# A change to a kernel

A Trainium2 kernel in raw Bass. Each change is traced through the code before it is run; then its result is given, and at the end why.

## The inputs

The reference program's inputs, by name, type and shape:

~~~text
L0_attn_x: float32 [2, 1024, 256]
L0_attn_Wqk: float32 [256, 256]
L0_attn_bqk: float32 [256]
L0_attn_Wv: float32 [256, 256]
L0_attn_bv: float32 [256]
L0_attn_Wu: float32 [256, 256]
L0_attn_bu: float32 [256]
L0_attn_Wo: float32 [256, 256]
L0_attn_bo: float32 [256]
L0_attn_ln_g: float32 [256]
L0_attn_ln_b: float32 [256]
L0_ffn_gate_w: float32 [8, 256]
L0_ffn_w1: float32 [8, 512, 256]
L0_ffn_w2: float32 [8, 256, 512]
L0_ffn_w3: float32 [8, 512, 256]
~~~

## The kernel

This version passes the check below. Parts that the changes do not touch are left out, as marked.

~~~python
import math
from contextlib import ExitStack
import concourse.bass as bass
from concourse import mybir
F32 = mybir.dt.float32
F16 = mybir.dt.float16
I32 = mybir.dt.int32
ALU = mybir.AluOpType
ACT = mybir.ActivationFunctionType
AX = mybir.AxisListType
P = 128
D = 256
KD = D // P
TOKENS = 2048
BATCHES = 2
TT = TOKENS // P
TB = TT // BATCHES
NP = TT // 2
HD = 16
E = 8
I = 512
IC = I // P
TOPK = 2
ST = TOPK * TOKENS // P + E - 1
PADS = ST - TOPK * TOKENS // P
WCOLS = 2 * KD * I + IC * D
W1, W3, W2 = 0, KD * I, 2 * KD * I
ROW = D + 2
AC = E + 4 * D
GATE, WU, WQ, WO = 0, E, E + D, E + 3 * D
SCALE = 64.0
K_SCALE = SCALE
V_SCALE = 2.0 * SCALE
KV_SCALE = 1.0 / K_SCALE
EPS = 1e-5
BIG = 1e30
CH = 4
XM = CH + (TT - CH) // 2
DVE_TURNED = (5, 9, 13)
DVE_LO = 13
POOL_COLS = W2 * 3 // 4
NEWTON = 3
ROUTE_WORDS = 3 * TT * E + 2 * TOPK * TT * E + 6 * TT + TOPK * TT + E * TT + 5 * E + E * E \
    + ST * (E - 1) + ST + PADS * E + PADS
RSQRT_OPS = 2 + 3 * NEWTON
def build(nc, x, wattn, wexp, params, bias_rows, out):
    ctx = ExitStack()
    with ctx:
        def sb(name, shape, dt=F32):
            return ctx.enter_context(nc.sbuf_tensor(name, shape, dt))
        def psum(name):
            return ctx.enter_context(nc.psum_tensor(name, [P, 512], F32))
        def sem(name):
            return ctx.enter_context(nc.semaphore(name))
        def view(base, start, shape, dt=F32):
            n = 1
            for s in shape:
                n *= s
            words = n if dt != F16 else n // 2
            v = base[:, start:start + words]
            if dt != F32:
# ... lines 62 to 67 left out
        regions = sb("regions", [P, (E + 2) * WCOLS])
# ... lines 69 to 89 left out
        before = sb("before", [P, E, E])
        step128 = sb("step128", [P, TT])
        tile_no = sb("tile_no", [P, ST])
        pad_no = sb("pad_no", [P, PADS])
        stats = sb("stats", [P, TT, 6])
# ... lines 95 to 101 left out
        padslot = sb("padslot", [P, PADS], I32)
        tile_expert = sb("tile_expert", [P, ST], I32)
        kv16 = sb("kv16", [P, BATCHES, 2, KD * P], F16)
        kvm = sb("kvm", [P, KD, P])
        log_scale = sb("log_scale", [P, 1])
# ... lines 107 to 134 left out
        slots = nc.dram_tensor("slots", [ST * P, ROW], F32, kind="Internal").ap()
# ... lines 136 to 185 left out
        kl_ready = sem("kl_ready")
        kT_done = sem("kT_done")
        kv_mm = sem("kv_mm")
        kvm_ready = sem("kvm_ready")
        kv_hi = sem("kv_hi")
        kv_ready = sem("kv_ready")
        xg_loaded = [sem(f"xg_loaded{r}") for r in range(4)]
        meta_loaded = [sem(f"meta_loaded{r}") for r in range(4)]
        hT_done = [sem(f"hT_done{r}") for r in range(2)]
        a_done = sem("a_done")
        b_done = sem("b_done")
        s_ready = sem("s_ready")
        h_ready = sem("h_ready")
        hh_ready = sem("hh_ready")
        hl_ready = sem("hl_ready")
        y_done = sem("y_done")
        y_ready = sem("y_ready")
        y_added = sem("y_added")
        u_done = sem("u_done")
        uT_ready = sem("uT_ready")
        gates_ready = sem("gates_ready")
        o_done = sem("o_done")
        c_stats = sem("c_stats")
        c_mv = sem("c_mv")
        c_rstd = sem("c_rstd")
        n_ready = sem("n_ready")
        nh_ready = sem("nh_ready")
        nl_ready = sem("nl_ready")
        nT_done = sem("nT_done")
        yT_ready = sem("yT_ready")
        z_ready = sem("z_ready")
        zh_ready = sem("zh_ready")
        zl_ready = sem("zl_ready")
        f_done = sem("f_done")
        fin_ready = sem("fin_ready")
        fin_added = sem("fin_added")
        held = sem("held")
        def wait(eng, semaphore, value):
            if not (isinstance(value, int) and value <= 0):
                eng.wait_ge(semaphore, value)
        def is_first(s):
            return isinstance(s, int) and s == 0
        def hold(eng, semaphore, value):
            eng.wait_ge(semaphore, value)
            eng.sem_inc(held, 1)
        x_tiles = x.rearrange("(t p) d -> p t d", p=P)
        out_pairs = out[0:TOKENS, :].rearrange("(i j p) d -> p i j d", j=2, p=P)
        slot_tiles = slots.rearrange("(s p) c -> p s c", p=P)
        slots16 = slots.bitcast(F16).rearrange("(s p) c -> s p c", p=P)
        xrow16 = xrow[:, :, 0:D].bitcast(F16)
        STEPS = [(2, NP // BATCHES + 1, 0), (NP // BATCHES + 1, NP + 1, 1)]
        TAIL = range(4 * (NP + 1), ST)
        block = ctx.enter_context(nc.Block())
        @block.sync
        def _(sp):
            sp.dma_start(view(area, 0, [CH, D]), x_tiles[:, 0:CH, :]).then_inc(x_first, 16)
            sp.dma_start(qv_bias[:], bias_rows[0:2 * D].partition_broadcast(2)).then_inc(qv_bias_loaded, 16)
            sp.dma_start(view(area, CH * D, [XM - CH, D]), x_tiles[:, CH:XM, :]).then_inc(x_mid, 16)
            sp.dma_start(view(area, XM * D, [TT - XM, D]), x_tiles[:, XM:TT, :]).then_inc(x_last, 16)
            sp.dma_start(attn32, wattn).then_inc(attn_loaded, 16)
            sp.dma_start(par[:], params).then_inc(bias_loaded, 16)
            sp.dma_start(o_bias[:], bias_rows[2 * D:3 * D].partition_broadcast(P)).then_inc(bias_loaded, 16)
            def load_expert(e):
                sp.dma_start(regions[:, (e + 2) * WCOLS:(e + 3) * WCOLS], wexp[e]).then_inc(raw_loaded[e], 16)
            for e in range(E - 1):
                load_expert(e)
            sp.wait_ge(attn_lo, 1 + KD)
            load_expert(E - 1)
            def transpose_k(g):
                sp.wait_ge(kl_ready, CH * (g + 1))
                sp.dma_start_transpose(kT[:, CH * g:CH * (g + 1), :, :].rearrange("p t c i -> p (t c) i"),
                                       krow[:, :, :].rearrange("p t d -> p (t d)")).then_inc(kT_done, 16)
            transpose_k(0)
            transpose_k(1)
            sp.dma_start(out[0:TOKENS, :], x).then_inc(base_written, 16)
            sp.wait_ge(consts_ready, 1)
            sp.dma_start(out[TOKENS:TOKENS + P, :], padrow[:, 0:D]).then_inc(base_written, 16)
            transpose_k(2)
            for g in range(TT // CH):
                sp.wait_ge(scattered1[g], 16 * CH)
            sp.wait_ge(pads_scattered, 16 * PADS)
            sp.wait_ge(scattered2, 16 * TT)
            sp.wait_ge(w_lo, E - 2)
            def load_x(t, r, first=False):
                if not first:
                    hold(sp, b_done, t - 3)
                sp.dma_start_transpose(
                    xg[r], slots16[bass.ds(t, 1), :, 0:2 * D].rearrange("a p c -> (a p) c")
                ).then_inc(xg_loaded[r], 16)
            def slot_step(t, r, first=False, more=True):
                r2 = r % 2
                hold(sp, hl_ready, t + 1)
                if not (first and r < 2):
                    hold(sp, y_done, t - 1)
                sp.dma_start_transpose(hT[r2], h16[r2][:, :, :].rearrange("p h i -> p (h i)")
                                       ).then_inc(hT_done[r2], 16)
                if more:
                    load_x(t + 3, (r + 3) % 4, first and r == 0)
                if not first:
                    hold(sp, y_added, 16 * (t - 3))
                sp.dma_start(meta[r], slot_tiles[:, bass.ds(t, 1), D:ROW].rearrange("p a c -> p (a c)")
                             ).then_inc(meta_loaded[r], 16)
            for r in range(3):
                load_x(r, r, True)
            transpose_k(3)
            for r in range(4):
                slot_step(r, r, first=True)
            with sp.Fori(1, NP + 1) as s:
                for r in range(4):
                    slot_step(4 * s + r, r)
            for t in TAIL:
                slot_step(t, t % 4, more=t + 3 < ST)
            sp.wait_ge(y_added, 16 * ST)
            sp.wait_ge(fin_added, 16 * NP)
        @block.gpsimd
        def _(pool):
            g = nc.gpsimd
            g.memset(ident[:], 0.0).then_inc(pool_const, 1)
            g.memset(strict[:], 1.0).then_inc(pool_const, 1)
            g.memset(kv_mask[:], KV_SCALE / (K_SCALE * V_SCALE)).then_inc(pool_const, 1)
            g.memset(before[:], 1.0).then_inc(pool_const, 1)
            g.memset(padrow[:], 0.0).then_inc(pool_const, 1)
            g.memset(ones[:], 1.0).then_inc(pool_const, 1)
            g.iota(rev[:], pattern=[[-1, E]], base=E, channel_multiplier=0,
                   allow_small_or_imprecise_dtypes=True).then_inc(pool_const, 1)
            g.iota(step128[:], pattern=[[P, TT]], base=0, channel_multiplier=0,
                   allow_small_or_imprecise_dtypes=True).then_inc(pool_const, 1)
            g.iota(tile_no[:], pattern=[[1, ST]], base=0, channel_multiplier=0,
                   allow_small_or_imprecise_dtypes=True).then_inc(pool_const, 1)
            g.iota(pad_no[:], pattern=[[P, PADS]], base=0, channel_multiplier=1,
                   allow_small_or_imprecise_dtypes=True).then_inc(pool_const, 1)
            g.iota(xrow[:, :, D:D + 1].bitcast(I32), pattern=[[P, TT], [0, 1]], base=0,
                   channel_multiplier=1).then_inc(pool_const, 1)
            g.iota(row_no[:], pattern=[[0, 1]], base=0, channel_multiplier=1,
                   allow_small_or_imprecise_dtypes=True).then_inc(pool_const, 1)
            pool.wait_ge(pool_const, 12)
            g.affine_select(out=ident[:], in_=ident[:], compare_op=ALU.not_equal, fill=1.0, base=0,
                            pattern=[[-1, P]], channel_multiplier=1).then_inc(pool_const, 1)
            g.affine_select(out=strict[:], in_=strict[:], compare_op=ALU.is_gt, fill=0.0, base=0,
                            pattern=[[1, P]], channel_multiplier=-1).then_inc(pool_const, 1)
            g.affine_select(out=before[:], in_=before[:], compare_op=ALU.is_gt, fill=0.0, base=0,
                            pattern=[[1, E], [-1, E]], channel_multiplier=0).then_inc(pool_const, 1)
            blocks = kv_mask[:, :].rearrange("p (g d) -> p g d", d=HD)
            g.affine_select(out=blocks, in_=blocks, compare_op=ALU.is_ge, fill=0.0, base=0,
                            pattern=[[-HD, P // HD], [0, HD]], channel_multiplier=1).then_inc(pool_const, 1)
            g.iota(padrow[:, D:D + 1].bitcast(I32), pattern=[[0, 1]], base=TOKENS,
                   channel_multiplier=1).then_inc(pool_const, 1)
            pool.wait_ge(pool_const, 17)
            g.affine_select(out=blocks, in_=blocks, compare_op=ALU.is_ge, fill=0.0, base=HD - 1,
                            pattern=[[HD, P // HD], [0, HD]], channel_multiplier=-1).then_inc(consts_ready, 1)
            pool.wait_ge(qv_bias_loaded, 16)
            g.tensor_scalar(qv_bias[:, 0:D], qv_bias[:, 0:D], SCALE, SCALE, ALU.mult, ALU.add
                            ).then_inc(bias_scaled, 1)
            g.tensor_scalar(qv_bias[:, D:2 * D], qv_bias[:, D:2 * D], SCALE, None, ALU.mult
                            ).then_inc(bias_scaled, 1)
            for t in range(DVE_LO):
                pool.wait_ge(xh_ready, t + 1)
                g.tensor_tensor(xrow16[:, t, D:2 * D], xn32[:, t, :], xrow16[:, t, 0:D],
                                ALU.subtract).then_inc(xl_ready, 1)
            pool.wait_ge(bias_hi, 1)
            g.tensor_scalar(qv_bias32[:], qv_bias16[:], row_no[:, 0:1], None, ALU.mult).then_inc(bias_lo, 1)
            pool.wait_ge(bias_lo, 1)
            g.tensor_tensor(qv_bias16[:], qv_bias[:], qv_bias32[:], ALU.subtract).then_inc(bias_lo, 1)
            pool.wait_ge(w_scaled, 1)
            g.tensor_tensor(w16[:, 0, 1, 0:POOL_COLS], regions[:, 2 * WCOLS:2 * WCOLS + POOL_COLS],
                            w16[:, 0, 0, 0:POOL_COLS], ALU.subtract).then_inc(w_lo_pool, 1)
            def scatter(index, row):
                return g.indirect_dma_start(slots, bass.IndirectOffsetOnAxis(ap=index, axis=0), row, None)
            pool.wait_ge(slot_ready, 1)
            pool.wait_ge(xl_ready, DVE_LO)
            pool.wait_ge(xl_dve, TT - DVE_LO)
            pool.wait_ge(gate_ready, 2)
            for t in range(TT):
                scatter(slot[:, 0, t:t + 1], xrow[:, t, :]).then_inc(scattered1[t // CH], 16)
            pool.wait_ge(slot_ready, 2)
            for c in range(PADS):
                scatter(padslot[:, c:c + 1], padrow[:]).then_inc(pads_scattered, 16)
            for c in range(TT // CH):
                pool.wait_ge(gate2_placed, c + 1)
                for t in range(CH * c, CH * (c + 1)):
                    scatter(slot[:, 1, t:t + 1], xrow[:, t, :]).then_inc(scattered2, 16)
            def add_expert(t, r, r2):
                hold(pool, y_ready, t + 1)
                g.indirect_dma_start(out, bass.IndirectOffsetOnAxis(ap=meta[r][:, 0:1].bitcast(I32), axis=0),
                                     ysb[r2], None, compute_op=ALU.add).then_inc(y_added, 16)
                pool.wait_ge(y_added, 16 * (t + 1))
            def add_attention(p):
                hold(pool, fin_ready, p + 1)
                g.dma_start(out_pairs[:, bass.ds(p, 1), :, :].rearrange("p a j d -> p (a j) d"), fin,
                            accum_op=ALU.add).then_inc(fin_added, 16)
                pool.wait_ge(fin_added, 16 * (p + 1))
            def step(s):
                add_expert(4 * s, 0, 0)
                add_expert(4 * s + 1, 1, 1)
                if not is_first(s):
                    add_attention(s - 1)
                add_expert(4 * s + 2, 2, 0)
                add_expert(4 * s + 3, 3, 1)
            pool.wait_ge(base_written, 32)
            step(0)
            step(1)
            for lo, hi, b in STEPS:
                with pool.Fori(lo, hi) as s:
                    step(s)
            for t in TAIL:
                add_expert(t, t % 4, t % 2)
        @block.scalar
        def _(act):
            a = nc.scalar
            act.wait_ge(log_scale_set, 1)
            a.activation(warm[:], log_scale[:], ACT.Exp).then_inc(warm_done, 1)
            act.wait_ge(bias_scaled, 2)
            a.activation(qv_bias16[:], qv_bias[:], ACT.Copy).then_inc(bias_hi, 1)
            def x_hi(t):
                act.wait_ge(xn_ready, t + 1)
                a.activation(xrow16[:, t, 0:D], xn32[:, t, :], ACT.Copy).then_inc(xh_ready, 1)
            def xT_out(t):
                act.wait_ge(x_turned, t + 1)
                a.activation(xT[:, t, :, :].rearrange("p c i -> p (c i)"), ps_x[t % CH][:],
                             ACT.Copy).then_inc(xT_act, 1)
            act.wait_ge(shift_ready, 1)
            for t in range(CH):
                a.activation(xn32[:, t, :], view(area, t * D, [D]), ACT.Identity, bias=shift[:, t:t + 1],
                             scale=rstd[:, t:t + 1]).then_inc(xn_ready, 1)
                x_hi(t)
            for t in range(CH):
                xT_out(t)
            act.wait_ge(attn_loaded, 16)
            a.activation(wa16[:, 0, :], attn32, ACT.Copy, scale=SCALE).then_inc(attn_hi, 1)
            x_hi(CH)
            x_hi(CH + 1)
            x_hi(CH + 2)
            for t in range(CH, TT):
                for more in (2 * t - 1, 2 * t):
                    if more < TT:
                        x_hi(more)
                if t not in DVE_TURNED:
                    xT_out(t)
            def raw(e):
                return regions[:, (e + 2) * WCOLS:(e + 3) * WCOLS]
            def hi(e):
                act.wait_ge(raw_loaded[e], 16)
                a.activation(w16[:, e, 0, :], raw(e), ACT.Copy, scale=SCALE).then_inc(w_hi, 1)
            hi(0)
            act.wait_ge(w_hi, 1)
            part = raw(0)[:, 0:POOL_COLS]
            a.activation(part, part, ACT.Copy, scale=SCALE).then_inc(w_scaled, 1)
            act.wait_ge(gap_ready, 1)
            a.activation(gate2[:], gap_in[:], ACT.Exp, scale=1.0 / SCALE).then_inc(gexp_ready, 1)
            hi(1)
            def exps(i):
                for r in range(CH):
                    t = CH * i + r
                    act.wait_ge(qv_done, t + 1)
                    if i > 0:
                        act.wait_ge(kl_ready, t + 1 - CH)
                        act.wait_ge(kv_mm, t + 1 - CH)
                    a.activation(kv32[r][:, 0:D], ps_qv[r][:, 0:D], ACT.Exp, bias=log_scale[:, 0:1],
                                 scale=1.0 / SCALE).then_inc(exps_ready, 1)
                    a.activation(kv32[r][:, D:2 * D], ps_qv[r][:, D:2 * D], ACT.Tanh, scale=0.5 / SCALE
                                 ).then_inc(exps_ready, 1)
            def halves(i, tiles=range(CH)):
                if i > 0:
                    act.wait_ge(kT_done, 16 * i)
                for r in tiles:
                    t = CH * i + r
                    act.wait_ge(kv32_ready, 2 * (t + 1))
                    a.activation(krow[:, r, 0:D], kv32[r][:, 0:D], ACT.Copy, bias=-SCALE
                                 ).then_inc(kh_ready, 1)
                    a.activation(kv32[r][:, 0:D], kv32[r][:, 0:D], ACT.Copy, bias=-SCALE
                                 ).then_inc(kh_ready, 1)
            def kv_halves(b):
                act.wait_ge(kvm_ready, 2 * (b + 1))
                a.activation(kv16[:, b, 0, :], kvm[:, :, :].rearrange("p c d -> p (c d)"), ACT.Copy
                             ).then_inc(kv_hi, 1)
            def u_out(p):
                act.wait_ge(u_done, p + 1)
                if p == 0:
                    act.wait_ge(bias_loaded, 32)
                for c in range(KD):
                    a.activation(uT[:, (p * KD + c) * 2 * P:(p * KD + c + 1) * 2 * P],
                                 ps_u[p % 2][:, c * 2 * P:(c + 1) * 2 * P], ACT.Identity,
                                 bias=par[:, 0, c:c + 1], scale=1.0 / SCALE).then_inc(uT_ready, 1)
# ... lines 469 to 489 left out
            act.wait_ge(w_lo, 4)
            hi(6)
            u_out(4)
            u_out(5)
            exps(3)
            act.wait_ge(w_lo, 5)
            hi(7)
            halves(3)
            u_out(6)
            u_out(7)
            a.activation(warm[:], log_scale[:], ACT.Silu).then_inc(warm_done, 1)
            kv_halves(1)
            def silu(t, r2):
                act.wait_ge(a_done, t + 1)
                wait(act, h_ready, t - 1)
                a.activation(s32[r2], ps_a[r2][:], ACT.Silu, scale=1.0 / SCALE).then_inc(s_ready, 1)
            def h_hi(t, r2, visit2):
                act.wait_ge(h_ready, t + 1)
                wait(act, hT_done[r2], 16 * visit2)
                a.activation(h16[r2][:, 0, :], h32[r2], ACT.Copy).then_inc(hh_ready, 1)
            def y_out(t, r, r2, visit):
                act.wait_ge(y_done, t + 1)
                act.wait_ge(meta_loaded[r], 16 * (visit + 1))
                wait(act, y_added, 16 * (t - 1))
                a.activation(ysb[r2], ps_y[r2][:, 0:D], ACT.Copy, scale=meta[r][:, 1:2]
                             ).then_inc(y_ready, 1)
            def u_gates(p):
                pair = uT[:, bass.ds(p * KD * 2 * P, KD * 2 * P)]
                if is_first(p):
                    act.wait_ge(uT_ready, KD * NP)
                a.activation(pair, pair, ACT.Silu).then_inc(gates_ready, 1)
            def n_hi(p):
                act.wait_ge(n_ready, 2 * (p + 1))
                if is_first(p):
                    act.wait_ge(kT_done, 16 * (TT // CH))
                wait(act, nT_done, p)
                a.activation(n16[:, :, 0:D], n32, ACT.Copy).then_inc(nh_ready, 1)
            def y_norm(p):
                act.wait_ge(nT_done, p + 1)
                wait(act, z_ready, p)
                for c in range(KD):
                    a.activation(yT[:, c, :], ps_c0[:, c * 2 * P:(c + 1) * 2 * P], ACT.Identity,
                                 bias=par[:, 2, c:c + 1], scale=par[:, 1, c:c + 1]).then_inc(yT_ready, 1)
            def z_hi(p):
                act.wait_ge(z_ready, p + 1)
                wait(act, f_done, p)
                a.activation(z16[:, 0, :], z32, ACT.Copy).then_inc(zh_ready, 1)
            def step(s, b):
                t = 4 * s
                p = None if is_first(s) else s - 1
                silu(t, 0)
                h_hi(t, 0, 2 * s)
                if p is not None:
                    u_gates(p)
                    y_out(t - 2, 2, 0, s - 1)
                silu(t + 1, 1)
                if p is not None:
                    n_hi(p)
                h_hi(t + 1, 1, 2 * s)
                if p is not None:
                    y_out(t - 1, 3, 1, s - 1)
                silu(t + 2, 0)
                h_hi(t + 2, 0, 2 * s + 1)
                y_out(t, 0, 0, s)
                if p is not None:
                    y_norm(p)
                    z_hi(p)
                silu(t + 3, 1)
                h_hi(t + 3, 1, 2 * s + 1)
                y_out(t + 1, 1, 1, s)
            act.wait_ge(w_lo, E - 1)
            step(0, 0)
            step(1, 0)
            for lo, hi, b in STEPS:
                with act.Fori(lo, hi) as s:
                    step(s, b)
            for t in TAIL:
                silu(t, t % 2)
                h_hi(t, t % 2, t // 2)
                y_out(t - 2, (t - 2) % 4, t % 2, (t - 2) // 4)
            for t in range(ST - 2, ST):
                y_out(t, t % 4, t % 2, t // 4)
        @block.vector
        def _(dve):
            v = nc.vector
            v.memset(log_scale[:], math.log(SCALE) - 1.0).then_inc(log_scale_set, 1)
            def rsqrt(y, var, ve, sq, eps, done, call):
                n = [RSQRT_OPS * call]
                def link(instruction):
                    n[0] = n[0] + 1
                    instruction.then_inc(done, 1)
                    dve.wait_ge(done, n[0])
                link(v.tensor_scalar(ve, var, eps, None, ALU.add))
                link(v.tensor_scalar(y.bitcast(I32), ve.bitcast(I32), -0.5, float(0x5f3759df),
                                     ALU.mult, ALU.add))
                for _ in range(NEWTON):
                    link(v.tensor_tensor(sq, y, y, ALU.mult))
                    link(v.scalar_tensor_tensor(sq, sq, -0.5, ve, ALU.mult, ALU.mult))
                    link(v.scalar_tensor_tensor(y, sq, 1.5, y, ALU.add, ALU.mult))
            def norm(t0, n, call):
                for t in range(t0, t0 + n):
                    if t == CH:
                        dve.wait_ge(x_mid, 16)
                    if t == XM:
                        dve.wait_ge(x_last, 16)
                    v.bn_stats(stats[:, t, :], area[:, t * D:(t + 1) * D]).then_inc(st_done, 1)
                for t in range(t0, t0 + n):
                    dve.wait_ge(st_done, t + 1)
                    v.bn_aggr(mv[:, t, :], stats[:, t, :]).then_inc(mv_done, 1)
                dve.wait_ge(mv_done, t0 + n)
                rsqrt(rstd[:, t0:t0 + n], mv[:, t0:t0 + n, 1:2].rearrange("p t a -> p (t a)"),
                      newton[:, 0, t0:t0 + n], newton[:, 1, t0:t0 + n], EPS, rstd_done, call)
                v.scalar_tensor_tensor(shift[:, t0:t0 + n], mv[:, t0:t0 + n, 0:1].rearrange("p t a -> p (t a)"),
                                       -1.0, rstd[:, t0:t0 + n], ALU.mult, ALU.mult).then_inc(shift_ready, 1)
            def rows(t0, n):
                for t in range(t0, t0 + n):
                    v.tensor_scalar(xn32[:, t, :], area[:, t * D:(t + 1) * D], rstd[:, t:t + 1], shift[:, t:t + 1],
                                    ALU.mult, ALU.add).then_inc(xn_ready, 1)
            def attn_part(chunks, c0, c1):
                def cols(u):
                    return u.rearrange("p (k c) -> p k c", c=AC)[:, chunks, c0:c1]
                v.scalar_tensor_tensor(cols(wa16[:, 1, :]), cols(attn32), SCALE, cols(wa16[:, 0, :]),
                                       ALU.mult, ALU.subtract).then_inc(attn_lo, 1)
            def x_lo_dve(t):
                dve.wait_ge(xh_ready, t + 1)
                v.tensor_tensor(xrow16[:, t, D:2 * D], xn32[:, t, :], xrow16[:, t, 0:D],
                                ALU.subtract).then_inc(xl_dve, 1)
            def xT_out_dve(t):
                dve.wait_ge(x_turned, t + 1)
                v.tensor_copy(xT[:, t, :, :].rearrange("p c i -> p (c i)"), ps_x[t % CH][:]
                              ).then_inc(xT_dve, 1)
# ... lines 621 to 633 left out
            def expert_lo(e):
                dve.wait_ge(w_hi, e + 1)
                v.scalar_tensor_tensor(w16[:, e, 1, :], regions[:, (e + 2) * WCOLS:(e + 3) * WCOLS], SCALE,
                                       w16[:, e, 0, :], ALU.mult, ALU.subtract).then_inc(w_lo, 1)
            def k_map(t):
                r = t % CH
                dve.wait_ge(exps_ready, 2 * t + 2)
                v.scalar_tensor_tensor(kv32[r][:, 0:D], kv32[r][:, 0:D], SCALE, ps_qv[r][:, 0:D],
                                       ALU.min, ALU.max).then_inc(kv32_ready, 1)
            def v_map(t):
                r = t % CH
                dve.wait_ge(exps_ready, 2 * t + 2)
                v.scalar_tensor_tensor(kv32[r][:, D:2 * D], kv32[r][:, D:2 * D], 1.0,
                                       ps_qv[r][:, D:2 * D], ALU.add, ALU.mult).then_inc(kv32_ready, 1)
            def kv_maps(i):
                for t in range(CH * i, CH * (i + 1)):
                    k_map(t)
                    v_map(t)
            at = [TT * D - ROUTE_WORDS]
            def tmp(shape):
                n = 1
                for s in shape:
                    n *= s
                at[0] += n
                return view(area, at[0] - n, shape)
            count = [0]
            def chain(instruction, meanwhile=None, t=0):
                count[0] += 1
                instruction.then_inc(route_step, 1)
                if meanwhile:
                    meanwhile(t)
                dve.wait_ge(route_step, count[0])
# ... lines 666 to 672 left out
            sums = tmp([E, E])
            expf = tmp([ST, E - 1])
            expn = tmp([ST])
            padf = tmp([PADS, E])
            padn = tmp([PADS])
            def per_tile(u):
                return u.unsqueeze(2).broadcast_to([P, TT, E])
            def per_expert(u):
                return u.unsqueeze(1).broadcast_to([P, TT, E])
# ... lines 682 to 697 left out
            def first_expert_rest(_):
                dve.wait_ge(w_hi, 1)
                v.scalar_tensor_tensor(w16[:, 0, 1, POOL_COLS:WCOLS],
                                       regions[:, 2 * WCOLS + POOL_COLS:3 * WCOLS], SCALE,
                                       w16[:, 0, 0, POOL_COLS:WCOLS], ALU.mult, ALU.subtract
                                       ).then_inc(w_lo_0, 1)
# ... lines 704 to 733 left out
            chain(v.tensor_tensor(end, base, tiles, ALU.add), k_map, 2)
            chain(v.tensor_tensor(expf, end[:, 0:E - 1].unsqueeze(1).broadcast_to([P, ST, E - 1]),
                                  tile_no[:].unsqueeze(2).broadcast_to([P, ST, E - 1]), ALU.is_le), v_map, 2)
            chain(v.tensor_reduce(expn, expf, AX.X, ALU.add), k_map, 3)
            v.tensor_copy(tile_expert[:], expn).then_inc(slot_ready, 1)
            def k_lo(i):
                for r in range(CH):
                    t = CH * i + r
                    dve.wait_ge(kh_ready, 2 * (t + 1))
                    v.tensor_tensor(krow[:, r, D:2 * D], kv32[r][:, 0:D], krow[:, r, 0:D],
                                    ALU.subtract).then_inc(kl_ready, 1)
            def kv_blocks(b):
                dve.wait_ge(kv_mm, TB * (b + 1))
                if b > 0:
                    dve.wait_ge(kv_ready, b)
                for c in range(KD):
                    v.tensor_tensor(kvm[:, c, :], ps_kv[c][:, 0:P], kv_mask[:], ALU.mult
                                    ).then_inc(kvm_ready, 1)
            def kv_lo(b):
                dve.wait_ge(kv_hi, b + 1)
                v.tensor_tensor(kv16[:, b, 1, :], kvm[:, :, :].rearrange("p c d -> p (c d)"),
                                kv16[:, b, 0, :], ALU.subtract).then_inc(kv_ready, 1)
            def second_gates(c):
                dve.wait_ge(scattered1[c], 16 * CH)
                v.tensor_copy(xrow[:, CH * c:CH * (c + 1), D + 1:D + 2],
                              gate2[:, CH * c:CH * (c + 1)].unsqueeze(2)).then_inc(gate2_placed, 1)
# ... lines 760 to 777 left out
            expert_lo(7)
            k_lo(3)
            kv_blocks(1)
            kv_lo(1)
            def h_mul(t, r2):
                dve.wait_ge(b_done, t + 1)
                dve.wait_ge(s_ready, t + 1)
                wait(dve, hh_ready, t - 1)
                v.scalar_tensor_tensor(h32[r2], ps_b[r2][:], 1.0 / SCALE, s32[r2],
                                       ALU.mult, ALU.mult).then_inc(h_ready, 1)
            def h_lo(t, r2):
                dve.wait_ge(hh_ready, t + 1)
                v.tensor_tensor(h16[r2][:, 1, :], h32[r2], h16[r2][:, 0, :], ALU.subtract
                                ).then_inc(hl_ready, 1)
            def center(p):
                dve.wait_ge(o_done, p + 1)
                if is_first(p):
                    dve.wait_ge(kT_done, 16 * (TT // CH))
                for j in range(2):
                    v.bn_stats(stats2[:, j, :], ps_c1[:, j * D:(j + 1) * D]).then_inc(c_stats, 1)
                for j in range(2):
                    hold(dve, c_stats, 2 * p + j + 1)
                    v.bn_aggr(mv2[:, j, :], stats2[:, j, :]).then_inc(c_mv, 1)
                dve.wait_ge(c_mv, 2 * p + 2)
                rsqrt(rstd2, mv2[:, :, 1:2].rearrange("p t a -> p (t a)"), newton[:, 0, 0:2],
                      newton[:, 1, 0:2], EPS, c_rstd, p)
                for j in range(2):
                    v.tensor_scalar(n32[:, j, :], ps_c1[:, j * D:(j + 1) * D], mv2[:, j, 0:1],
                                    rstd2[:, j:j + 1], ALU.subtract, ALU.mult).then_inc(n_ready, 1)
            def n_lo(p):
                dve.wait_ge(nh_ready, p + 1)
                v.tensor_tensor(n16[:, :, D:2 * D], n32, n16[:, :, 0:D], ALU.subtract
                                ).then_inc(nl_ready, 1)
            def z_mul(p):
                dve.wait_ge(yT_ready, 2 * (p + 1))
                dve.wait_ge(gates_ready, p + 1)
                v.tensor_tensor(z32, yT[:, :, :].rearrange("p c t -> p (c t)"),
                                uT[:, bass.ds(p * KD * 2 * P, KD * 2 * P)], ALU.mult).then_inc(z_ready, 1)
            def z_lo(p):
                dve.wait_ge(zh_ready, p + 1)
                v.tensor_tensor(z16[:, 1, :], z32, z16[:, 0, :], ALU.subtract).then_inc(zl_ready, 1)
            def finish(p):
                dve.wait_ge(f_done, p + 1)
                wait(dve, fin_added, 16 * p)
                v.scalar_tensor_tensor(fin, ps_c1[:, :].rearrange("p (j d) -> p j d", d=D), 1.0 / SCALE,
                                       o_bias[:].unsqueeze(1).broadcast_to([P, 2, D]),
                                       ALU.mult, ALU.add).then_inc(fin_ready, 1)
            def step(s, b):
                t = 4 * s
                p = None if is_first(s) else s - 1
                h_mul(t, 0)
                h_lo(t, 0)
                if p is not None:
                    center(p)
                h_mul(t + 1, 1)
                h_lo(t + 1, 1)
                if p is not None:
                    n_lo(p)
                h_mul(t + 2, 0)
                h_lo(t + 2, 0)
                if p is not None:
                    z_mul(p)
                    z_lo(p)
                h_mul(t + 3, 1)
                h_lo(t + 3, 1)
                if p is not None:
                    finish(p)
            dve.wait_ge(w_lo, E - 1)
            step(0, 0)
            step(1, 0)
            for lo, hi, b in STEPS:
                with dve.Fori(lo, hi) as s:
                    step(s, b)
            for t in TAIL:
                h_mul(t, t % 2)
                h_lo(t, t % 2)
        @block.tensor
        def _(pe):
            mm = nc.tensor.matmul
            PASSES = ((0, 0), (0, 1), (1, 0))
            def turn_x(t):
                if t < DVE_LO:
                    pe.wait_ge(xl_ready, t + 1)
                else:
                    pe.wait_ge(xl_dve, t + 1 - DVE_LO)
                if t >= CH:
                    wait_xT(t - CH)
                for c in range(2 * KD):
                    last = mm(ps_x[t % CH][:, c * P:(c + 1) * P], xrow16[:, t, c * P:(c + 1) * P], ident[:],
                              start=True, stop=True)
                last.then_inc(x_turned, 1)
            def wait_xT(t):
                if t in DVE_TURNED:
                    pe.wait_ge(xT_dve, DVE_TURNED.index(t) + 1)
                else:
                    pe.wait_ge(xT_act, t + 1 - sum(u < t for u in DVE_TURNED))
            def score(t):
                wait_xT(t)
                for k in range(KD):
                    for n, (w, d) in enumerate(PASSES):
                        last = mm(ps_gate[:, t * E:(t + 1) * E], xT[:, t, KD * d + k, :],
                                  wa16[:, w, k * AC + GATE:k * AC + GATE + E],
                                  start=(k == 0 and n == 0), stop=(k == KD - 1 and n == 2))
                last.then_inc(scores_done, 1)
            pe.wait_ge(consts_ready, 1)
            for t in range(TT):
                turn_x(t)
                if t == CH + 2:
                    pe.wait_ge(attn_lo, 1)
                if t >= CH + 2:
                    score(t - CH - 2)
            for t in range(TT - CH - 2, TT):
                score(t)
            def qv(t):
                r = t % CH
                wait(pe, kv32_ready, 2 * (t + 1 - CH))
                mm(ps_qv[r][:], ones[0:2, :], qv_bias16[:], start=True, stop=False)
                for k in range(KD):
                    for n, (w, d) in enumerate(PASSES):
                        last = mm(ps_qv[r][:], xT[:, t, KD * d + k, :],
                                  wa16[:, w, k * AC + WQ:k * AC + WQ + 2 * D],
                                  start=False, stop=(k == KD - 1 and n == 2))
                last.then_inc(qv_done, 1)
# ... lines 901 to 915 left out
            def kv(t):
                r = t % CH
                start, stop = t % TB == 0, t % TB == TB - 1
                pe.wait_ge(kh_ready, 2 * (t + 1))
                pe.wait_ge(kv32_ready, 2 * (t + 1))
                if t == TB:
                    pe.wait_ge(kvm_ready, KD)
                for c in range(KD):
                    last = mm(ps_kv[c][:, 0:P], kv32[r][:, c * P:(c + 1) * P],
                              kv32[r][:, D + c * P:D + (c + 1) * P], start=start, stop=stop,
                              skip_group_check=True)
                last.then_inc(kv_mm, 1)
# ... lines 928 to 954 left out
            def expert_of(t):
                return pe.value_load(tile_expert[0:1, bass.ds(t, 1)], min_val=0, max_val=E - 1)
            def hidden(t, r, r2, visit):
                e = expert_of(t)
                pe.wait_ge(xg_loaded[r], 16 * (visit + 1))
                for bank_, col, done, taken in ((ps_a[r2], W1, a_done, s_ready), (ps_b[r2], W3, b_done, h_ready)):
                    wait(pe, taken, t - 1)
                    for k in range(KD):
                        at = col + k * I
                        for n, (w, d) in enumerate(PASSES):
                            last = mm(bank_[:], xg[r][:, KD * d + k, :],
                                      w16[:, bass.ds(e, 1), w, at:at + I].rearrange("p a c -> p (a c)"),
                                      start=(k == 0 and n == 0), stop=(k == KD - 1 and n == 2))
                    last.then_inc(done, 1)
            def down(t, r2, visit2):
                e = expert_of(t)
                pe.wait_ge(hT_done[r2], 16 * (visit2 + 1))
                wait(pe, y_ready, t - 1)
                for c in range(IC):
                    at = W2 + c * D
                    for n, (w, d) in enumerate(PASSES):
                        last = mm(ps_y[r2][:, 0:D], hT[r2][:, IC * d + c, :],
                                  w16[:, bass.ds(e, 1), w, at:at + D].rearrange("p a c -> p (a c)"),
                                  start=(c == 0 and n == 0), stop=(c == IC - 1 and n == 2))
                last.then_inc(y_done, 1)
            def q_kv(p, b):
                wait(pe, fin_ready, p)
                for j in range(2):
                    for c in range(KD):
                        for n, (w, d) in enumerate(PASSES):
                            last = mm(ps_c1[:, j * D + c * P:j * D + (c + 1) * P],
                                      kT[:, bass.ds(2 * p + j, 1), KD * d + c, :].rearrange("p a i -> p (a i)"),
                                      kv16[:, b, w, c * P:(c + 1) * P],
                                      start=(n == 0), stop=(n == 2))
                last.then_inc(o_done, 1)
            def turn(p):
                pe.wait_ge(nl_ready, p + 1)
                wait(pe, yT_ready, 2 * p)
                for c in range(KD):
                    for j in range(2):
                        for w in range(2):
                            last = mm(ps_c0[:, c * 2 * P + j * P:c * 2 * P + (j + 1) * P],
                                      n16[:, j, w * D + c * P:w * D + (c + 1) * P], ident[:],
                                      start=(w == 0), stop=(w == 1))
                last.then_inc(nT_done, 1)
            def project(p):
                pe.wait_ge(zl_ready, p + 1)
                for j in range(2):
                    for c in range(KD):
                        at = c * AC + WO
                        for n, (w, d) in enumerate(PASSES):
                            last = mm(ps_c1[:, j * D:(j + 1) * D],
                                      z16[:, d, c * 2 * P + j * P:c * 2 * P + (j + 1) * P],
                                      wa16[:, w, at:at + D],
                                      start=(c == 0 and n == 0), stop=(c == KD - 1 and n == 2))
                last.then_inc(f_done, 1)
            def step(s, b):
                t = 4 * s
                p = None if is_first(s) else s - 1
                hidden(t, 0, 0, s)
                if p is not None:
                    down(t - 2, 0, 2 * s - 1)
                    if is_first(p):
                        pe.wait_ge(kT_done, 16 * (TT // CH))
                        pe.wait_ge(kv_ready, BATCHES)
                    q_kv(p, b)
                hidden(t + 1, 1, 1, s)
                if p is not None:
                    down(t - 1, 1, 2 * s - 1)
                hidden(t + 2, 2, 0, s)
                down(t, 0, 2 * s)
                if p is not None:
                    turn(p)
                hidden(t + 3, 3, 1, s)
                down(t + 1, 1, 2 * s)
                if p is not None:
                    project(p)
            pe.wait_ge(slot_ready, 3)
            pe.wait_ge(w_lo_pool, 1)
            pe.wait_ge(w_lo_0, 1)
            pe.wait_ge(w_lo, E - 1)
            pe.wait_ge(uT_ready, 2 * NP)
            step(0, 0)
            step(1, 0)
            for lo, hi, b in STEPS:
                with pe.Fori(lo, hi) as s:
                    step(s, b)
            for t in TAIL:
                hidden(t, t % 4, t % 2, t // 4)
                down(t - 2, t % 2, (t - 2) // 2)
            for t in range(ST - 2, ST):
                down(t, t % 2, t // 2)
def kernel(**inputs):
    import numpy as np
    import concourse.bacc as bacc
    from concourse.bass_utils import run_bass_kernel_spmd
    def get(name):
        return np.ascontiguousarray(inputs["L0_" + name])
    x = get("attn_x")
    shape = x.shape
    rows = [get("ffn_gate_w").T, get("attn_Wu"), get("attn_Wqk"), get("attn_Wv"), get("attn_Wo")]
    wattn = np.concatenate(rows, axis=1).reshape(KD, P, AC).transpose(1, 0, 2).reshape(P, KD * AC)
    def chunks(w):
        e, k, m = w.shape
        return w.reshape(e, k // P, P, m).transpose(0, 2, 1, 3).reshape(e, P, k // P * m)
    wexp = np.concatenate([chunks(get("ffn_w1").transpose(0, 2, 1)), chunks(get("ffn_w3").transpose(0, 2, 1)),
                           chunks(get("ffn_w2").transpose(0, 2, 1))], axis=2)
    params = np.stack([get(n).reshape(KD, P).T for n in ("attn_bu", "attn_ln_g", "attn_ln_b")], axis=1)
    bias_rows = np.concatenate([get("attn_bqk"), get("attn_bv"), get("attn_bo")])
    arrays = {"x": x.reshape(TOKENS, D), "wattn": wattn, "wexp": wexp, "params": params,
              "bias_rows": bias_rows}
    arrays = {n: np.ascontiguousarray(a) for n, a in arrays.items()}
    nc = bacc.Bacc("TRN2", target_bir_lowering=False, num_devices=1)
    args = [nc.dram_tensor(n, a.shape, mybir.dt.from_np(a.dtype), kind="ExternalInput").ap()
            for n, a in arrays.items()]
    out = nc.dram_tensor("out", (TOKENS + P, D), F32, kind="ExternalOutput").ap()
    build(nc, *args, out)
    r = run_bass_kernel_spmd(nc, [arrays], core_ids=[0])
    return r.results[0]["out"][0:TOKENS].reshape(shape)
~~~

## The check

Each version is built for the chip and then run in the instruction-level simulator with its race detector on. The run must end, and the outputs must be finite and agree with the reference within bounds. A version can fail by a data race, a semaphore race, a deadlock, NaN or inf, wrong values, a read of memory that it has not written, or a refusal by the build. The simulator fills memory that was never written with NaN and refuses most reads of bytes that still belong to an earlier tile.

## Change 1, to the kernel above

~~~diff
--- before.py
+++ after.py
@@ -233,8 +233,8 @@
         slot_tiles = slots.rearrange("(s p) c -> p s c", p=P)
         slots16 = slots.bitcast(F16).rearrange("(s p) c -> s p c", p=P)
         xrow16 = xrow[:, :, 0:D].bitcast(F16)
-        STEPS = [(2, NP // BATCHES + 1, 0), (NP // BATCHES + 1, NP + 1, 1)]
-        TAIL = range(4 * (NP + 1), ST)
+        STEPS = [(1, NP // BATCHES, 0), (NP // BATCHES, NP, 1)]
+        TAIL = range(4 * NP, ST)
         block = ctx.enter_context(nc.Block())
         @block.sync
         def _(sp):
@@ -290,7 +290,7 @@
             transpose_k(3)
             for r in range(4):
                 slot_step(r, r, first=True)
-            with sp.Fori(1, NP + 1) as s:
+            with sp.Fori(1, NP) as s:
                 for r in range(4):
                     slot_step(4 * s + r, r)
             for t in TAIL:
@@ -377,13 +377,11 @@
             def step(s):
                 add_expert(4 * s, 0, 0)
                 add_expert(4 * s + 1, 1, 1)
-                if not is_first(s):
-                    add_attention(s - 1)
+                add_attention(s)
                 add_expert(4 * s + 2, 2, 0)
                 add_expert(4 * s + 3, 3, 1)
             pool.wait_ge(base_written, 32)
             step(0)
-            step(1)
             for lo, hi, b in STEPS:
                 with pool.Fori(lo, hi) as s:
                     step(s)
@@ -536,30 +534,26 @@
                 a.activation(z16[:, 0, :], z32, ACT.Copy).then_inc(zh_ready, 1)
             def step(s, b):
                 t = 4 * s
-                p = None if is_first(s) else s - 1
                 silu(t, 0)
                 h_hi(t, 0, 2 * s)
-                if p is not None:
-                    u_gates(p)
+                u_gates(s)
+                if not is_first(s):
                     y_out(t - 2, 2, 0, s - 1)
                 silu(t + 1, 1)
-                if p is not None:
-                    n_hi(p)
+                n_hi(s)
                 h_hi(t + 1, 1, 2 * s)
-                if p is not None:
+                if not is_first(s):
                     y_out(t - 1, 3, 1, s - 1)
                 silu(t + 2, 0)
                 h_hi(t + 2, 0, 2 * s + 1)
                 y_out(t, 0, 0, s)
-                if p is not None:
-                    y_norm(p)
-                    z_hi(p)
+                y_norm(s)
+                z_hi(s)
                 silu(t + 3, 1)
                 h_hi(t + 3, 1, 2 * s + 1)
                 y_out(t + 1, 1, 1, s)
             act.wait_ge(w_lo, E - 1)
             step(0, 0)
-            step(1, 0)
             for lo, hi, b in STEPS:
                 with act.Fori(lo, hi) as s:
                     step(s, b)
@@ -824,27 +818,21 @@
                                        ALU.mult, ALU.add).then_inc(fin_ready, 1)
             def step(s, b):
                 t = 4 * s
-                p = None if is_first(s) else s - 1
                 h_mul(t, 0)
                 h_lo(t, 0)
-                if p is not None:
-                    center(p)
+                center(s)
                 h_mul(t + 1, 1)
                 h_lo(t + 1, 1)
-                if p is not None:
-                    n_lo(p)
+                n_lo(s)
                 h_mul(t + 2, 0)
                 h_lo(t + 2, 0)
-                if p is not None:
-                    z_mul(p)
-                    z_lo(p)
+                z_mul(s)
+                z_lo(s)
                 h_mul(t + 3, 1)
                 h_lo(t + 3, 1)
-                if p is not None:
-                    finish(p)
+                finish(s)
             dve.wait_ge(w_lo, E - 1)
             step(0, 0)
-            step(1, 0)
             for lo, hi, b in STEPS:
                 with dve.Fori(lo, hi) as s:
                     step(s, b)
@@ -1010,32 +998,29 @@
                 last.then_inc(f_done, 1)
             def step(s, b):
                 t = 4 * s
-                p = None if is_first(s) else s - 1
                 hidden(t, 0, 0, s)
-                if p is not None:
+                if not is_first(s):
                     down(t - 2, 0, 2 * s - 1)
-                    if is_first(p):
-                        pe.wait_ge(kT_done, 16 * (TT // CH))
-                        pe.wait_ge(kv_ready, BATCHES)
-                    q_kv(p, b)
+                q_kv(s, b)
                 hidden(t + 1, 1, 1, s)
-                if p is not None:
+                if not is_first(s):
                     down(t - 1, 1, 2 * s - 1)
                 hidden(t + 2, 2, 0, s)
                 down(t, 0, 2 * s)
-                if p is not None:
-                    turn(p)
+                turn(s)
                 hidden(t + 3, 3, 1, s)
                 down(t + 1, 1, 2 * s)
-                if p is not None:
-                    project(p)
+                project(s)
             pe.wait_ge(slot_ready, 3)
             pe.wait_ge(w_lo_pool, 1)
             pe.wait_ge(w_lo_0, 1)
             pe.wait_ge(w_lo, E - 1)
             pe.wait_ge(uT_ready, 2 * NP)
+            pe.wait_ge(kT_done, 16)
+            pe.wait_ge(kv_ready, 1)
             step(0, 0)
-            step(1, 0)
+            pe.wait_ge(kT_done, 16 * (TT // CH))
+            pe.wait_ge(kv_ready, BATCHES)
             for lo, hi, b in STEPS:
                 with pe.Fori(lo, hi) as s:
                     step(s, b)
~~~

### Trace

1. Hunks in diff order.
 - `STEPS` becomes (1,4,0),(4,8,1); `TAIL` becomes 32..38.
 - SP: the `Fori` runs 1..7.
 - Pool: `add_attention(s)` sits in every step and `step(1)` goes. It touches `fin`, `out`, `fin_ready`, `fin_added`.
 - ACT: `u_gates`, `n_hi`, `y_norm`, `z_hi` take s; `y_out(t-2)` and `y_out(t-1)` are skipped only at s=0.
 - DVE: `center`, `n_lo`, `z_mul`, `z_lo`, `finish` take s.
 - PE: `q_kv`, `turn`, `project` take s. The waits for `kT_done` 64 and `kv_ready` 2 move to after `step(0, 0)`; waits for 16 and 1 come before it. Banks: `ps_c0`, `ps_c1`.

2. Loop bounds. NP = 8 and ST = 32 + 7 = 39. Static step 0, then s = 1..3 with b=0 and s = 4..7 with b=1. Pair p covers tiles 2p and 2p+1, and TB = 8, so pairs 0..3 belong to batch 0 and 4..7 to batch 1. Every pair gets its batch. The five engines' steps cover slot tiles 0..31; `TAIL` covers 32..38. SP's last loop trip loads x up to 34; tail tiles 32..35 load 35..38, and `more` stops there.

3. Do the tails join? In step 7, t=28, PE issues `down` 26, 27, 28, 29; the tail starts with `down(30)`. ACT's `y_out` likewise ends at 29 and resumes at 30 with r = 2 and visit 7. At t=32 `h_hi` has visit2 = 16, the count of earlier uses of `hT[0]`. Pool runs `add_expert(32)` next. `fin_added` ends at 16·8, which SP awaits. The counts meet.

4. Can step 0 deadlock, now that it contains attention? PE: `hidden(0)`, `q_kv(0)`, `hidden(1)`, `hidden(2)`, `down(0)`, `turn(0)`, `hidden(3)`, `down(1)`, `project(0)`. DVE `center(0)` needs `o_done` 1 and `kT_done` 64. SP issues `transpose_k(3)` after only three `load_x` and before any `slot_step`, needing `kl_ready` 16 from `k_lo(3)`, which precedes DVE's steps. So 64 arrives.
 ACT `n_hi(0)` needs `n_ready` 2 from `center`; `h_hi(1)` follows, and DVE's `h_lo(1)` then `n_lo(0)` give `nl_ready` for `turn(0)`. `y_out(0)` needs `down(0)`, issued before `turn`. `y_norm` needs `nT_done` 1; DVE `z_mul(0)` follows `h_lo(2)`, whose `b_done` 3 precedes `turn`. `z_hi`, `z_lo` release `project(0)`, then `finish(0)`. No cycle.

5. Pool in step 0: does `add_attention(0)` block anything needed for `fin_ready` 1? It follows `add_expert(0)` and `add_expert(1)`, which need `y_ready` 1 and 2. ACT's `y_out(1)` waits `y_added` for 0, so is skipped. `finish(0)` has no Pool wait at p=0. In step 1 `y_out(2)` needs `y_added` 16 and `y_out(3)` needs 32, both already served before `add_attention(0)`. The accumulating DMAs into `out` each wait for their own completion, so two never overlap; `base_written` 32 precedes them.

6. Middle trip s=4: `q_kv(4)` waits `fin_ready` 4, so `finish(3)` has read `ps_c1`. `turn(4)` waits `yT_ready` 8; `z_hi(4)` waits `f_done` 4; `finish(4)` waits `fin_added` 64. The last trip has 7, 14, 7 and 112 in those places.

7. Operands of the early `q_kv(0)`: it reads `kT` tiles 0 and 1 and `kv16[:, 0]`. `kT_done` 16 could be ambiguous if transposes overlapped, since the Trainium skill says two DMAs sharing a semaphore can fill each other's count. `halves(i)` waits `kT_done` 16·i before rewriting `krow`, and `transpose_k(i)` waits `kl_ready` 4(i+1), which follows that rewrite. Transposes are therefore serial, and 16 means group 0 landed. Group 3 writes tiles 12..15, not tiles 0 and 1. `kv_ready` 1 follows `kv_lo(0)`, which itself waited for `kv_hi` 1, so both halves are present. `kv_lo(1)` writes another slice. Step 1 onward waits for 64 and 2, before the first batch 1 read at s=4.

8. What else did the removed waits order? The old `kv_ready` 2 put DVE's `kv_blocks(1)` reads of `ps_kv` before `q_kv(0)` writes `ps_c1`. Now PE can reach `q_kv(0)` with `w_lo` 7, given by `expert_lo(7)` ahead of `kv_blocks(1)`, `uT_ready` 16, and `xg_loaded[0]`. None of these proves `kv_blocks(1)` done. Does `ps_c1` share a bank with `ps_kv`? The allocation lines are left out. The skill gives eight banks; `ps_qv` four, `ps_kv` two and `ps_u` two fill one phase, while `ps_a`, `ps_b`, `ps_y` two each plus `ps_c0`, `ps_c1` fill the next.

9. Bounding that question: `hidden(0)` and `hidden(1)` write `ps_a` and `ps_b` without any `kv_blocks(1)` wait in the passing code too, so those four should not be `ps_kv`. `ps_kv` then lies among `ps_y`, `ps_c0`, `ps_c1`. `ps_y` is safe: `down(0)` waits `hT_done`, hence `hl_ready` from DVE after `kv_lo(1)`. If `ps_c1` takes a `ps_u` bank, `pe.wait_ge(uT_ready, 2 * NP)` closes it, ACT having evacuated all u. If it takes a `ps_qv` bank, `kv(t)`'s `kv32_ready` and `exps_ready` chain closes it. Only a `ps_kv` bank would race; no printed line shows one.

10. Other attention buffers in step 0: `n32` is written by DVE after `kv_lo(1)` and `kT_done` 64; `n16` by ACT after the same 64; `ps_c0` by `turn(0)` after `nl_ready`; `uT` in place by `u_gates(0)` after `uT_ready` 16. `yT`, `z32`, `z16` and `fin` come later in those chains. Whatever `krow` or `kv32` bytes they reuse are retired by then (`kv_blocks(1)` waited for `kv_mm` 16).

11. Weighing: bounds, counts, batch mapping and liveness all hold on the printed lines. The riskiest access is `q_kv(0)` into `ps_c1` before `kv_ready` 2; its operands are closed by `kT_done` 16 and `kv_ready` 1, and its bank by the `uT_ready` wait if the bank was `ps_u`. A data race through a `ps_kv` alias remains the one open possibility. The forecast is a pass, with that reserve.

Verdict before the run: it passes the check (chance of passing: 66 in 100).

### Result

The version passed the check.

## Why change 1 passed

A near version failed with a data race:

~~~text
RaceCondition: Single-core race (core 0)
READ(regions) without proper synchronization with prior op WRITE(regions) which is Activation instruction #277, but this READ is only synchronized with Activation instructions through #274. The current op is SDMA packets on HWDGE queue of SP (qSPDynamicHW) engines 0,1,2,3,4,5,6,7,8,9,10,11,12,13,14,15 (#132 on engine 0).
Prior Instruction I-1231 : ACT Activation wait:S[hT_done0]>=288 out=[dt.float16@regions_set+55328:[[61440, 128], [1, 512]]] in=[dt.float32@regions_set+26640:[[30720, 128], [1, 512]], 0, 1, 0] func=ActivationFunctionType.Copy  update:S[hh_ready]++1
[cut]
~~~

From that version to this one:

~~~diff
--- before.py
+++ after.py
@@ -291,5 +291,5 @@
             for r in range(4):
                 slot_step(r, r, first=True)
-            with sp.Fori(1, NP + 1) as s:
+            with sp.Fori(1, NP) as s:
                 for r in range(4):
                     slot_step(4 * s + r, r)
~~~

The easiest break is SP's loop bound, because `TAIL` now starts at tile 32. Here `sp.Fori(1, NP)` runs s = 1..7, so SP covers tiles 4..31 after the static 0..3, and `TAIL` takes 32..38. Each `h16` tile is transposed once, behind `hold(sp, hl_ready, t + 1)`.

The near version kept `NP + 1`. Its trip s = 8 did tiles 32..35, then `TAIL` did them again. `hT_done[0]` reached 288 = 16 · 18 from even tiles 0..34, so ACT's `h_hi(36)` (visit2 = 18, the printed `wait:S[hT_done0]>=288`) could write `h16[0]` while SP reissued a transpose. Its holds were already met by the first pass. The message names the ACT write and a later SP read; that the read is the repeated tile 32 (or 34) transpose is likely. In the earlier kernel `NP + 1` was right, since `TAIL` began at 4 · (NP + 1) = 36.

The rule is from the code: a counting wait whose value assumes one visit per tile, as ACT's wait on `hT_done` does here, protects a buffer only if the engine that raises the count visits each tile once. `q_kv(0)` is covered by `kT_done` 16 and `kv_ready` 1, with serial transposes.

The trace in hindsight. Step 2 decided the point the near run shows: SP's loop ends at tile 31 and `TAIL` resumes at 32. It checked the loads and coverage but did not work out what a second visit would do to `hT_done`. Steps 4 to 7 carried liveness and the early `q_kv(0)` operands. Steps 8 and 9 rested on left-out bank allocation lines and ended open on a `ps_kv` alias with `ps_c1`; the pass shows the simulator's detector found no such conflict, though not which bank `ps_c1` uses. Nothing about timing on a chip is shown by it.

To carry over. When the split between a static start, a loop and a tail moves, list the tiles each engine visits: a repeat on one engine reads a buffer again after the first visit's completion count has already let a later write in.
